# A change to a kernel

A Trainium2 kernel in raw Bass. Each change is traced through the code before it is run; then its result is given, and at the end why.

## The inputs

The reference program's inputs, by name, type and shape:

~~~text
r_dense: float32 [2048, 13]
r_sparse: int32 [2048, 26]
L0_rec_tables: float32 [26, 1250, 32]
L0_rec_lin_sparse_w: float32 [26, 1250]
L0_rec_lin_dense_w: float32 [13]
L0_rec_conv1_w: float32 [128, 676]
L0_rec_conv1_b: float32 [128]
L0_rec_conv2_w: float32 [128, 1664]
L0_rec_conv2_b: float32 [128]
L0_rec_cin_w: float32 [128, 1]
L0_rec_cin_b: float32 [1]
L0_rec_W1: float32 [845, 1024]
L0_rec_b1: float32 [1024]
L0_rec_W2: float32 [1024, 512]
L0_rec_b2: float32 [512]
L0_rec_W3: float32 [512, 256]
L0_rec_b3: float32 [256]
L0_rec_deep_w: float32 [256, 1]
L0_rec_deep_b: float32 [1]
L0_rec_bias: float32 [1]
~~~

## The kernel

This version passes the check below. Parts that the changes do not touch are left out, as marked.

~~~python
from contextlib import ExitStack
import numpy as np
import concourse.bass as bass
from concourse import mybir
F32 = mybir.dt.float32
F32R = mybir.dt.float32r
I32 = mybir.dt.int32
ALU = mybir.AluOpType
ACT = mybir.ActivationFunctionType
AX_X = mybir.AxisListType.X
P = 128
B, M, V, D, ND = 2048, 26, 1250, 32, 13
ROW = D + 1
TILES = B // P
STEP_D = 8
STEPS = D // STEP_D
Q = STEP_D // 2
COLS = STEP_D * P
CHUNK = 512
H = 64
PAIRS = M // 2
K1 = 3
NU = PAIRS + K1
F1N, F2N, F3N = 1024, 512, 256
KD = 7
DEEP_ROWS = M * ROW + ND
LAST_E = M * ROW - (KD - 1) * P
LAST_K = LAST_E + ND
X_LOADS = 2 * (KD + 1)
X_LOADED_AT = range(F1N // P, F1N // P + 4)
GROUPS = B // CHUNK
QUARTER = P // 4
PAIR_ROWS = ((1, slice(QUARTER, 3 * QUARTER)), (0, slice(0, QUARTER)), (0, slice(3 * QUARTER, P)))
# ... lines 34 to 36 left out
LAYER_ROWS = (KD, F1N // P, F2N // P)
HIDDEN = (F1N + F2N) // P
assert len(ACCS) % 2 == 0
PER_GROUP = 16
ORDER = [0, 1, 2, 3, 8, 4, 5, 9, 6, 7, 10, 11, 12]
BY_PE = (3, 4, 6, 7, 9, 10)
assert sorted(ORDER) == list(range(PAIRS))
BY_DMA = tuple(n for n in range(PAIRS) if n not in BY_PE)
STEP_WORK = (
# ... lines 46 to 49 left out
    ("first", 0),
    ("of_this", (0, 1, 2)),
    ("fill", (6, 7)),
    ("first", 1),
    ("fill", (9, 10)),
    ("of_this", (3, 4, 5, 6, 7)),
# ... lines 56 to 65 stand in the diff
        fills = [use for use in fills if not is_k(use)]
    if ahead == 0 or sl != SL_DEEP:
        fills = [use for use in fills if not is_d(use)]
    return fills
def is_k(use):
# ... lines 71 to 77 left out
assert all(group_of(BY_PE[i]) != group_of(BY_PE[i + 1]) for i in range(0, len(BY_PE), 2))
def fill_at(sl, use, ahead):
    return sum(len(step_fills(i, ahead)) for i in range(sl)) + step_fills(sl, ahead).index(use)
def before(place, ahead):
    past = [(-1, use) for use in step_fills(STEPS - 1, 1)]
    here = [(sl, use) for sl in range(STEPS) for use in step_fills(sl, ahead)]
    return (past + here)[len(past) + place - SLOTS]
TILE_FILLS = sum(len(step_fills(sl, 1)) for sl in range(STEPS))
assert TILE_FILLS % SLOTS == 0 and PRO_FILLS % SLOTS == 0
# ... lines 87 to 92 stand in the diff
    free = [r for r in rows if r not in pairs]
    for h in range(M):
# ... lines 95 to 101 stand in the diff
            return ctx.enter_context(nc.sbuf_tensor(name, shape, dt))
        def pb(name, shape, dt=F32):
            return ctx.enter_context(nc.psum_tensor(name, shape, dt))
        def sem(name):
            return ctx.enter_context(nc.semaphore(name))
        dense_rows = sb("dense_rows", [ND, B])
        x_hi = sb("x_hi", [P, KD, CHUNK], F32R)
        x_lo = sb("x_lo", [P, KD, CHUNK], F32R)
# ... lines 110 to 113 left out
        lin_sum = sb("lin_sum", [P, TILES])
# ... lines 115 to 128 left out
        IDX_N = TILES * M
        def at_start(n, first_col, pattern, **sizes):
            return sum2[:, first_col:first_col + n].rearrange(pattern, **sizes)
        raw_idx = at_start(IDX_N, 0, "p (t m) -> p t m", m=M).bitcast(I32)
        field_base = at_start(IDX_N, IDX_N, "p (t m) -> p t m", m=M).bitcast(I32)
        wrapped = at_start(IDX_N, 2 * IDX_N, "p (t m) -> p t m", m=M)
# ... lines 135 to 139 left out
        idx_all = sc("idx_all", [P, TILES, M], I32)
        idx_stage = sc("idx_stage", [P, M], I32)
        emb = sc("emb", [P, M, ROW])
        deep_t = sc("deep_t", [P, KD, P])
        deep_halves = sc("deep_halves", [P, 2, KD, P], F32R)
        sel = sc("sel", [P, NU, P], F32R)
        w1s = sc("w1s", [P, K1, P])
        w2s = sc("w2s", [P, PAIRS, H])
        sq = [sc(f"sq{k}", [P, COLS]) for k in range(K1)]
# ... lines 149 to 156 stand in the diff
        x0t = [sc(f"x0t{i}", [P, CHUNK], F32R) for i in range(STEPS)]
        xk = [sc(f"xk{i}", [P, COLS]) for i in range(2)]
        r1 = sc("r1", [P, STEPS + 1, CHUNK])
        r2 = sc("r2", [P, STEPS + 1, CHUNK])
        cin.close()
        w_hi.append(sb("w_hi1", [P, F1N // P, P], F32R))
        w_lo.append(sb("w_lo1", [P, F1N // P, P], F32R))
# ... lines 164 to 166 left out
        h3 = sb("h3", [P, F3N // P, B])
        bc = [pb(f"bc{i}", [P, COLS]) for i in range(SLOTS)]
        xn = pb("xn", [P, CHUNK])
        y2 = pb("y2", [P, CHUNK])
# ... lines 171 to 177 stand in the diff
        w2_loaded = sem("w2_loaded")
        deep_loaded = sem("deep_loaded")
        end_loaded = sem("end_loaded")
        w_loaded = [sem(f"w_loaded{i}") for i in range(2)]
        iota_done = sem("iota_done")
        idx_step = sem("idx_step")
        w1_step = sem("w1_step")
        pads_cleared = sem("pads_cleared")
        sel_rounded = sem("sel_rounded")
        bias_summed = sem("bias_summed")
# ... lines 188 to 200 stand in the diff
        squared = sem("squared")
        multiplied = sem("multiplied")
        contracted = sem("contracted")
        k_contracted = sem("k_contracted")
# ... lines 205 to 222 left out
        ALL_STEPS = TILES * STEPS
        def filled_by(t, sl, use, ahead):
            return t * TILE_FILLS + (PRO_FILLS + fill_at(sl, use, ahead) + 1)
        def slot_of(sl, use, ahead):
            return fill_at(sl, use, ahead) % SLOTS
# ... lines 228 to 237 left out
        GATHERED = 16 * M
        DEEP_N = len(DEEP_PARTS)
        FOLDS = 2
        SUMS = STEPS - 1 + FOLDS
        def over_tiles(eng, tile):
            tile(0, True, 2)
            with eng.Fori(1, TILES - 2) as t:
                tile(t, False, 2)
            tile(TILES - 2, False, 1)
            tile(TILES - 1, False, 0)
        N_ACC = len(ACCS)
        def over_groups(eng, group):
            group(0, True, False)
# ... lines 251 to 271 stand in the diff
                sp.dma_start(bias2[H * c:H * c + H, :], conv2_b[H:2 * H].rearrange("(p o) -> p o", o=1)).then_inc(w2_loaded, 16)
            for dst, src in ((dense_rows[:, :], dense_t),
                             (bd1[:, :], b1), (bd2[:, :], b2), (bd3[:, :], b3)):
                sp.dma_start(dst, src).then_inc(deep_loaded, 16)
            for dst, src in ((wdo[:, :], deep_w),
                             (cw1[0:H, :], cin_w[0:H, :]), (cw1[H:P, :], cin_w[0:H, :]),
                             (cw2[0:H, :], cin_w[H:2 * H, :]),
                             (cw2[H:P, :], cin_w[H:2 * H, :]),
                             (cwd[:, :], lin_dense.rearrange("(p o) -> p o", o=1)),
                             (sc3[:, :], scalars)):
                sp.dma_start(dst, src).then_inc(end_loaded, 16)
            def load_weights(a):
                layer, m = ACCS[a]
                sp.dma_start(w_raw[a % 2][:, 0:LAYER_ROWS[layer], :], (W1, W2, W3)[layer][m]).then_inc(w_loaded[a % 2], 16)
            for a in range(2):
                load_weights(a)
            sp.wait_ge(dense_lowered, 2)
            for i in range(2):
                cols = slice(i * COLS, (i + 1) * COLS)
                sp.dma_start(dense_halves[0, :, cols], dense_hi[i].bitcast(F32)).then_inc(dense_dumped, 16)
                sp.dma_start(dense_halves[1, :, cols], dense_lo[i].bitcast(F32)).then_inc(dense_dumped, 16)
            def hold():
                sp.sem_inc(sp_held, 1)
            def dump(t):
                sp.wait_ge(deep_copied, t * DEEP_N + DEEP_N)
                hold()
                sp.dma_start(x0_rows[bass.ds(t, 1), 0:(KD - 1) * P, :].rearrange("t (k p) b -> p (t k) b", p=P),
                             deep_t[:, 0:KD - 1, :]).then_inc(dumped, 16)
# ... lines 300 to 326 stand in the diff
                    for k in range(KD):
                        rows = P if k < KD - 1 else LAST_E
                        src = x0_halves[bass.ds(g * (CHUNK // P), CHUNK // P), i, k * P:k * P + rows, :]
                        loads.append((x[0:rows, k, :].bitcast(F32).rearrange("p (t b) -> p t b", b=P),
                                      src.rearrange("t p b -> p t b")))
                    loads.append((x[LAST_E:LAST_K, KD - 1, :].bitcast(F32), dense_halves[i, :, bass.ds(g * CHUNK, CHUNK)]))
                for dst, src in loads[part * X_LOADS // parts:(part + 1) * X_LOADS // parts]:
                    sp.dma_start(dst, src).then_inc(x_loaded, 16)
            def spread_by_dma(t, sl, i):
                for f, parts in PAIR_ROWS:
                    first = (2 * ORDER[BY_DMA[i]] + f) * ROW + sl * STEP_D
                    row = x0_rows[bass.ds(t, 1), first:first + STEP_D, :].rearrange("t d b -> t (d b)")
                    sp.dma_start(xb[i][parts, :], row.to_broadcast([parts.stop - parts.start, COLS])).then_inc(spread[i], 16)
            def tile(t, is_first, ahead):
                for sl in range(STEPS):
                    s = t * STEPS + sl
                    for i, n in enumerate(BY_DMA):
                        if not (is_first and sl == 0):
                            sp.wait_ge(contracted, contracted_by(s - 1, n))
                            hold()
# ... lines 347 to 358 stand in the diff
                        sp.wait_ge(dense_dumped, 64)
# ... lines 360 to 373 stand in the diff
                    if not (is_last and a + 2 >= N_ACC):
                        sp.wait_ge(w_low, g * N_ACC + (a + 1))
                        hold()
                        load_weights((a + 2) % N_ACC)
                    if a in X_LOADED_AT and not is_last:
                        if a == X_LOADED_AT[0]:
                            sp.wait_ge(acc_ready, g * N_ACC + F1N // P)
                            hold()
                        load_x(g + 1, a - X_LOADED_AT[0], len(X_LOADED_AT))
            over_groups(sp, deep_group)
            sp.wait_ge(row_ready, 1)
            sp.dma_start(out.rearrange("(g n) -> g n", n=CHUNK),
                         orow[0:32 * (GROUPS - 1) + 1:32, :]).then_inc(stored, 16)
            sp.wait_ge(stored, 16)
        @block.gpsimd
        def _(pool):
            nc.gpsimd.iota(field_base, [[0, TILES], [V, M]], base=0, channel_multiplier=0).then_inc(iota_done, 1)
            for x in x0t:
                nc.gpsimd.memset(x[:, :].bitcast(F32), 0.0).then_inc(pads_cleared, 1)
            def hold():
                pool.sem_inc(pool_held, 1)
# ... lines 395 to 407 stand in the diff
                pool.wait_ge(read, s * each + each)
                if sl > 1:
                    pool.wait_ge(step, t * SUMS + (sl - 1))
                nc.gpsimd.tensor_tensor(total, r[:, 0, :] if sl == 1 else total, r[:, sl, :], ALU.add).then_inc(step, 1)
                if sl == STEPS - 1:
                    pool.wait_ge(step, t * SUMS + (STEPS - 1))
                    nc.gpsimd.tensor_tensor(total[:, 0:2 * P], total[:, 0:2 * P], total[:, 2 * P:4 * P], ALU.add).then_inc(step, 1)
# ... lines 415 to 492 stand in the diff
                for sl in range(STEPS):
                    s = t * STEPS + sl
                    start = is_first and sl == 0
                    for n in range(PAIRS):
                        if n == 0:
                            dve.wait_ge(xk_made, s * 2 + 2)
                        if n in BY_PE:
                            dve.wait_ge(filled, filled_by(t, sl, n, ahead))
                            if not start:
                                dve.wait_ge(contracted, contracted_by(s - 1, n))
                            x = bc[slot_of(sl, n, ahead)]
                        else:
                            i = BY_DMA.index(n)
                            dve.wait_ge(spread[i], s * (16 * len(PAIR_ROWS)) + 16 * len(PAIR_ROWS))
# ... lines 507 to 516 stand in the diff
            def deep_group(g, is_first, is_last):
                for a in range(N_ACC):
                    if not (is_last and a == N_ACC - 1):
                        lower_w(g, a + 1)
                    if a < HIDDEN:
                        dve.wait_ge(h_high, g * HIDDEN + (a + 1))
                        nc.vector.tensor_tensor(h_lo[:, a, :], h_raw[a % 2][:, :], h_hi[:, a, :], ALU.subtract).then_inc(h_low, 1)
            over_groups(dve, deep_group)
        @block.tensor
        def _(pe):
            def turn_deep(slot, ks):
                rows = emb[:, :, :].rearrange("p m e -> p (m e)")
                for at, k in enumerate(ks):
                    n = min(P, M * ROW - k * P)
                    last = nc.tensor.transpose(bc[slot][0:n, at * P:(at + 1) * P], rows[:, k * P:k * P + n], idf[:, :])
                last.then_inc(filled, 1)
            def spread_pair(n, slot, x):
                for c in range(2):
                    first = H * c + (H // 2) * group_of(n)
                    rows = slice(first, first + H // 2)
                    last = nc.tensor.matmul(bc[slot][:, c * CHUNK:(c + 1) * CHUNK], sel[rows, ORDER[n], :], x[rows, :],
                                            start=True, stop=True)
                last.then_inc(filled, 1)
            def spread_sum(k, slot, x):
                for c in range(2):
                    rows = slice(H * c, H * c + H)
                    last = nc.tensor.matmul(bc[slot][:, c * CHUNK:(c + 1) * CHUNK], sel[rows, PAIRS + k, :], x[rows, :],
                                            start=True, stop=True)
                last.then_inc(filled, 1)
            def contract_k(c):
                cols = slice(c * CHUNK, (c + 1) * CHUNK)
                for k in range(K1):
                    last = nc.tensor.matmul(xn[:, :], w1s[:, k, :], sq[k][:, cols], start=(k == 0), stop=(k == K1 - 1))
                last.then_inc(k_contracted, 1)
            def contract(n):
                src = product(n)
                for c in range(2):
                    last = nc.tensor.matmul(y2[H * c:H * c + H, :], w2s[:, ORDER[n], :], src[:, c * CHUNK:(c + 1) * CHUNK],
                                            start=(n == 0), stop=(n == PAIRS - 1))
                last.then_inc(contracted, 1)
            def slot_free(t, sl, use, is_first, ahead):
                place = fill_at(sl, use, ahead)
                if is_first and place < SLOTS:
                    pe.wait_ge(squared, place + 1)
                    return
                at, held = before(place, ahead)
                s = t * STEPS + at
# ... lines 564 to 567 left out
                else:
                    pe.wait_ge(deep_rounded, t * DEEP_N + (DEEP_N + held[1] + 1))
            def fill(t, sl, use, ahead):
                slot = slot_of(sl, use, ahead)
                s = t * STEPS + sl
                if is_product(use):
                    spread_pair(use, slot, x0t[sl])
                elif is_k(use):
                    if use[1] == 0:
                        pe.wait_ge(x0_loaded[(sl + 1) % 2], (t * (STEPS // 2) + ((sl + 1) // 2 + 1)) * (16 * ROW_LOADS))
# ... lines 578 to 595 stand in the diff
            contract_k(1)
            pe.wait_ge(w2_loaded, W2_LOADED)
            def add_term(w, x, start=False, stop=False):
                for g in range(GROUPS):
                    last = nc.tensor.matmul(xn[32 * g:32 * g + 1, 0:CHUNK], w, x[:, g * CHUNK:(g + 1) * CHUNK],
                                            start=start, stop=stop, skip_group_check=True)
                return last
# ... lines 603 to 608 left out
            def tile(t, is_first, ahead):
                for sl in range(STEPS):
                    s = t * STEPS + sl
                    start = is_first and sl == 0
                    final = ahead == 0 and sl == STEPS - 1
                    there = step_fills(sl, ahead)
                    for kind, what in STEP_WORK:
                        if kind == "fill":
                            uses = [use for use in what if use in there]
                            for use in uses:
                                if is_product(use):
                                    slot_free(t, sl, use, is_first, ahead)
# ... lines 621 to 624 left out
                        elif kind == "of_last" and not start:
# ... lines 626 to 628 left out
                            if final:
                                pe.wait_ge(xn_read, ALL_STEPS * 2)
                                pe.wait_ge(end_loaded, END_LOADED)
                                pe.wait_ge(lin_done, TILES)
# ... lines 633 to 640 left out
                        elif kind == "first" and not final:
                            if what == 0:
                                pe.wait_ge(squared, squared_by(s, K1 - 1))
                            pe.wait_ge(xn_read, s * 2 + (2 + what))
                            contract_k(what)
                    if final:
                        pe.wait_ge(r1_step, TILES * SUMS)
# ... lines 648 to 652 left out
            def deep_group(g, is_first, is_last):
                for a, (layer, m) in enumerate(ACCS):
# ... lines 655 to 658 left out
                    rows = LAYER_ROWS[layer]
                    for k in range(rows):
                        part = x_tile(k) if layer == 0 else slice(0, P)
                        if layer == 0:
                            hi, lo, at = x_hi, x_lo, k
                            if m == 0 and k == 0:
                                pe.wait_ge(x_loaded, g * (16 * X_LOADS) + 16 * X_LOADS)
                        else:
                            hi, lo, at = h_hi, h_lo, (layer - 1) * (F1N // P) + k
                            if m == 0:
                                pe.wait_ge(h_high, g * HIDDEN + (at + 1))
                                pe.wait_ge(h_low, g * HIDDEN + (at + 1))
                        for i, (w, x) in enumerate(((w_hi, hi), (w_lo, hi), (w_hi, lo))):
                            last = nc.tensor.matmul(bc[a % 2][:, 0:CHUNK], w[a % 2][part, k, :], x[part, at, :],
                                                    start=(k == 0 and i == 0), stop=(k == rows - 1 and i == 2))
                    last.then_inc(acc_ready, 1)
            over_groups(pe, deep_group)
            pe.wait_ge(r2_step, TILES * SUMS)
            add_term(cw2[:, :], sum2)
            pe.wait_ge(act_done, GROUPS * N_ACC)
            for k in range(F3N // P):
                last = add_term(wdo[:, k:k + 1], h3[:, k, :], stop=(k == F3N // P - 1))
            last.then_inc(out_ready, 1)
        @block.scalar
        def _(act):
            act.wait_ge(sel_loaded, SEL_LOADED)
            for i in range(2):
                half = slice(i * NU // 2, (i + 1) * NU // 2)
                nc.scalar.activation(sel[:, half, :], hp[i][:, :].rearrange("p (u o) -> p u o", o=P), ACT.Copy).then_inc(sel_rounded, 1)
            act.wait_ge(deep_loaded, DEEP_LOADED)
            for i in range(2):
                nc.scalar.activation(dense_hi[i], dense_rows[:, i * COLS:(i + 1) * COLS], ACT.Copy).then_inc(dense_rounded, 1)
            act.wait_ge(w1_loaded, W1_LOADED)
            nc.scalar.activation(xk[0][:, 0:1], bias1[:, :], ACT.Sigmoid)
            def upper_w(g, a):
                act.wait_ge(w_loaded[a % 2], weights_by(g, a))
# ... lines 695 to 717 stand in the diff
                cols = slice(c * CHUNK, (c + 1) * CHUNK)
                nc.scalar.activation(xk[slot][0:H, cols], xn[0:H, :], ACT.Sigmoid, bias=bias1[0:H, :])
                nc.scalar.activation(xk[slot][H:P, cols], xn[0:H, :], ACT.Sigmoid, bias=bias1[0:H, :]).then_inc(xk_made, 1)
                nc.scalar.activation(r1[H * c:H * c + H, sl, :], xn[H:P, :], ACT.Sigmoid, bias=bias1[H:P, :]).then_inc(xn_read, 1)
            def read_y2(s, sl):
# ... lines 723 to 732 stand in the diff
            for c in range(2):
                act.wait_ge(k_contracted, c + 1)
                read_xn(0, 0, c)
            act.wait_ge(w2_loaded, W2_LOADED)
            def tile(t, is_first, ahead):
                for sl in range(STEPS):
                    s = t * STEPS + sl
                    start = is_first and sl == 0
                    there = step_fills(sl, ahead)
                    for kind, what in STEP_WORK:
                        if kind == "fill":
                            for use in what:
                                if is_k(use) and use in there:
                                    act.wait_ge(filled, filled_by(t, sl, use, ahead))
                                    act.wait_ge(k_contracted, k_contracted_by(s - 1, 1))
# ... lines 748 to 754 stand in the diff
                            if sl == STEPS - 1 and not is_first:
# ... lines 756 to 761 stand in the diff
                                if sl == STEPS - 1:
                                    act.wait_ge(r1_step, t * SUMS + 1)
                                if sl == 1 and not is_first:
                                    act.wait_ge(r1_step, t * SUMS - (SUMS - (STEPS - 1)))
                            read_xn((sl + 1) % 2, (sl + 1) % STEPS, what)
            over_tiles(act, tile)
            read_y2(ALL_STEPS - 1, STEPS - 1)
            act.wait_ge(r1_step, TILES * SUMS)
            act.wait_ge(r2_step, TILES * SUMS)
            def deep_group(g, is_first, is_last):
                for a, (layer, m) in enumerate(ACCS):
                    base = g * N_ACC
                    if not (is_last and a == N_ACC - 1):
                        if not (is_first and a == 0):
                            act.wait_ge(acc_ready, base + a)
                        upper_w(g, a + 1)
                    act.wait_ge(acc_ready, base + (a + 1))
                    bias = (bd1, bd2, bd3)[layer][:, m:m + 1]
                    if a >= HIDDEN:
                        nc.scalar.activation(h3[:, m, bass.ds(g * CHUNK, CHUNK)], bc[a % 2][:, 0:CHUNK], ACT.Tanh,
                                             bias=bias).then_inc(act_done, 1)
                    else:
                        if not (is_first and a < 2):
                            act.wait_ge(h_low, g * HIDDEN + (a - 1))
                        nc.scalar.activation(h_raw[a % 2][:, :], bc[a % 2][:, 0:CHUNK], ACT.Tanh, bias=bias).then_inc(act_done, 1)
                        act.wait_ge(act_done, base + (a + 1))
                        nc.scalar.activation(h_hi[:, a, :], h_raw[a % 2][:, :], ACT.Copy).then_inc(h_high, 1)
# ... lines 789 to 791 left out
            rows = slice(0, 32 * (GROUPS - 1) + 1)
            nc.scalar.activation(orow[rows, :], xn[rows, :], ACT.Identity, bias=bias_out[rows, :]).then_inc(row_ready, 1)
def kernel(r_dense, r_sparse, L0_rec_tables, L0_rec_lin_sparse_w, L0_rec_lin_dense_w, L0_rec_conv1_w,
# ... lines 795 to 799 left out
    f = np.asarray
    table = np.concatenate([f(L0_rec_tables).reshape(M * V, D), f(L0_rec_lin_sparse_w).reshape(M * V, 1)], axis=1)
    conv1 = f(L0_rec_conv1_w)
    w1t = np.concatenate([conv1.T, np.zeros((1, P), np.float32)])
    row_a = np.full((P, K1), M * M)
    row_b = np.full((P, K1), M * M)
    select = np.zeros((2, 2, PER_GROUP, 2, NU, P), np.float32)
    for (k, p), (h, m) in feature_pairs().items():
        row_a[p, k] = h * M + m
        if m != h:
            row_b[p, k] = m * M + h
# ... lines 811 to 816 left out
    by_field = conv1.reshape(P, M, M)
    by_pair = f(L0_rec_conv2_w)[H:].reshape(H, H, PAIRS, 2)
    w2 = np.stack([by_pair[:, p % H, :, second_of_pair(p)].T for p in range(P)])
    deep1 = np.zeros((KD * P, F1N), np.float32)
    deep1[:M * ROW].reshape(M, ROW, F1N)[:, :D] = f(L0_rec_W1)[:M * D].reshape(M, D, F1N)
    deep1[M * ROW:DEEP_ROWS] = f(L0_rec_W1)[M * D:]
    def by_tile(w):
        return w.reshape(-1, P, w.shape[1] // P, P).transpose(2, 1, 0, 3)
# ... lines 825 to 831 stand in the diff
        "W1": by_tile(deep1), "b1": f(L0_rec_b1).reshape(-1, P).T, "W2": by_tile(f(L0_rec_W2)), "b2": f(L0_rec_b2).reshape(-1, P).T, "W3": by_tile(f(L0_rec_W3)),
        "b3": f(L0_rec_b3).reshape(-1, P).T, "deep_w": f(L0_rec_deep_w).reshape(-1, P).T,
        "select": select.reshape(P, NU, P), "ident_f": np.eye(P, dtype=np.float32),
    }
    nc = _bacc.Bacc("TRN2", target_bir_lowering=False, num_devices=1)
    arrays, args = {}, []
    for name, a in ins.items():
        a = np.ascontiguousarray(a)
        arrays[name] = a
        args.append(nc.dram_tensor(name, a.shape, _mybir.dt.from_np(a.dtype), kind="ExternalInput").ap())
    args.append(nc.dram_tensor("result", (B,), _mybir.dt.float32, kind="ExternalOutput").ap())
    build(nc, *args)
    r = _run(nc, [arrays], core_ids=[0])
    return r.results[0]["result"]
~~~

## The check

Each version is built for the chip and then run in the instruction-level simulator with its race detector on. The run must end, and the outputs must be finite and agree with the reference within bounds. A version can fail by a data race, a semaphore race, a deadlock, NaN or inf, wrong values, a read of memory that it has not written, or a refusal by the build. The simulator fills memory that was never written with NaN and refuses most reads of bytes that still belong to an earlier tile.

## Change 1, to the kernel above

~~~diff
--- before.py
+++ after.py
@@ -56,10 +56,11 @@
 )
 LEFT = STEP_WORK[1][1]
 SL_DEEP = 1
-DEEP_PARTS = range(0, 3), range(3, 5), range(5, KD)
+DEEP_PARTS = range(0, 3), range(3, KD - 1), range(KD - 1, KD)
 SLOTS = 3
 PRO_FILLS = 6
 DUMPS = 2
+HALF_DUMPS = 3
 def step_fills(sl, ahead):
     fills = [use for kind, what in STEP_WORK if kind == "fill" for use in what]
     if ahead == 0 and sl == STEPS - 1:
@@ -87,6 +88,8 @@
 AHEAD = 8, 16, 23
 assert AHEAD[-1] <= M
 ROW_LOADS = 4
+FIRST_FIELDS = range(0, 12), range(12, 24), range(24, M)
+assert all((ks[-1] + 1) * P <= (fields[-1] + 1) * ROW for ks, fields in zip(DEEP_PARTS, FIRST_FIELDS[:-1]))
 def feature_pairs():
     rows = [(k, p) for k in range(K1) for p in range(P)]
     pairs = {(0, h): (h, h) for h in range(M)}
@@ -95,7 +98,7 @@
         for m in range(h + 1, M):
             pairs[free.pop(0)] = (h, m)
     return pairs
-def build(nc, table, sparse, dense_t, lin_dense, pair_a, pair_b, diag_a, diag_b, w2rows, conv1_b, conv2_b,
+def build(nc, table, sparse, dense_t, lin_dense, pair_a, pair_b, diag_ab, w2rows, conv1_b, conv2_b,
           cin_w, scalars, W1, b1, W2, b2, W3, b3, deep_w, select, ident_f, out):
     with ExitStack() as ctx:
         def sb(name, shape, dt=F32):
@@ -149,8 +152,7 @@
         hp = [sc(f"hp{i}", [P, COLS]) for i in range(len(BY_PE))]
         xb_all = sc("xb", [P, len(BY_DMA) * COLS])
         xb = [xb_all[:, i * COLS:(i + 1) * COLS] for i in range(len(BY_DMA))]
-        da = xb_all[0:M, 0:M * P]
-        db = xb_all[0:M, M * P:2 * M * P]
+        diag_w = xb_all[0:M, 0:2 * M * P]
         diag = xb_all[0:M, 2 * M * P:(2 * M + 1) * P]
         dense_hi = [hp[2 + i][0:ND, :].bitcast(F32R) for i in range(2)]
         dense_lo = [hp[4 + i][0:ND, :].bitcast(F32R) for i in range(2)]
@@ -171,7 +173,7 @@
         x0_rows = nc.dram_tensor("x0_rows", (TILES, M * ROW, P), F32, kind="Internal").ap()
         dense_halves = nc.dram_tensor("dense_halves", (2, ND, B), F32, kind="Internal").ap()
         x0_halves = nc.dram_tensor("x0_halves", (TILES, 2, M * ROW, P), F32, kind="Internal").ap()
-        idx_loaded = sem("idx_loaded")
+        idx_loaded = [sem(f"idx_loaded{i}") for i in range(2)]
         ident_loaded = sem("ident_loaded")
         sel_loaded = sem("sel_loaded")
         w1_loaded = sem("w1_loaded")
@@ -188,13 +190,17 @@
         idx_staged = sem("idx_staged")
         pool_held = sem("pool_held")
         sp_held = sem("sp_held")
+        act_held = sem("act_held")
+        first_gathered = [sem(f"first_gathered{i}") for i in range(len(DEEP_PARTS))]
         gathered = sem("gathered")
         lin_done = sem("lin_done")
         x0_loaded = [sem(f"x0_loaded{i}") for i in range(2)]
         deep_rounded = sem("deep_rounded")
         deep_lowered = sem("deep_lowered")
+        first_halves = sem("first_halves")
         halves_dumped = sem("halves_dumped")
         deep_copied = sem("deep_copied")
+        first_rows = sem("first_rows")
         dumped = sem("dumped")
         spread = [sem(f"spread{i}") for i in range(len(BY_DMA))]
         filled = sem("filled")
@@ -251,21 +257,34 @@
             with eng.Fori(1, GROUPS - 1) as g:
                 group(g, False, False)
             group(GROUPS - 1, False, True)
+        def rows_of(ks):
+            return slice(0, LAST_E if ks[-1] == KD - 1 else P)
         def x_tile(k):
             return slice(0, LAST_K if k == KD - 1 else P)
         def weights_by(g, a):
             return g * (16 * N_ACC // 2) + 16 * (a // 2 + 1)
         block = ctx.enter_context(nc.Block())
-        IDENT_LOADED, SEL_LOADED, W1_LOADED, W2_LOADED, DEEP_LOADED, END_LOADED = 16, 32, 80, 48, 64, 112
+        IDENT_LOADED, SEL_LOADED, W1_LOADED, W2_LOADED, DEEP_LOADED, END_LOADED = 16, 32, 64, 48, 64, 112
+        FIRST_HALVES, FIRST_ROWS = 80, 48
+        def load_rows(eng, t, sl, c):
+            first = sl * STEP_D + c * Q
+            for half in range(2):
+                rows = x0_halves[bass.ds(t, 1), half, :, :].rearrange("t (m e) b -> (t m) e b", e=ROW)
+                start = H * c + half
+                eng.dma_start(x0t[sl][start:start + 2 * M:2, :].bitcast(F32),
+                              rows[:, first:first + Q, :].rearrange("m d b -> m (d b)")).then_inc(x0_loaded[sl % 2], 16)
+        W1_STEPS = 6
         @block.sync
         def _(sp):
-            sp.dma_start(raw_idx, sparse.rearrange("(t p) m -> p t m", p=P)).then_inc(idx_loaded, 16)
+            idx = sparse.rearrange("(t p) m -> p t m", p=P)
+            for i, ts in enumerate((slice(0, 1), slice(1, TILES))):
+                sp.dma_start(raw_idx[:, ts, :], idx[:, ts, :]).then_inc(idx_loaded[i], 16)
             sp.dma_start(idf[:, :], ident_f).then_inc(ident_loaded, 16)
             for i in range(2):
                 half = slice(i * NU // 2, (i + 1) * NU // 2)
                 sp.dma_start(hp[i][:, :].rearrange("p (u o) -> p u o", o=P), select[:, half, :]).then_inc(sel_loaded, 16)
             for dst, src in ((bias1[:, :], conv1_b.rearrange("(p o) -> p o", o=1)), (w1a, pair_a), (w1b, pair_b),
-                             (da, diag_a), (db, diag_b)):
+                             (diag_w, diag_ab)):
                 sp.dma_start(dst, src).then_inc(w1_loaded, 16)
             sp.dma_start(w2s[:, :, :], w2rows).then_inc(w2_loaded, 16)
             for c in range(2):
@@ -300,27 +319,30 @@
                 sp.dma_start(x0_rows[bass.ds(t, 1), (KD - 1) * P:M * ROW, :].rearrange("t p b -> p (t b)"),
                              deep_t[0:LAST_E, KD - 1, :]).then_inc(dumped, 16)
             def await_dump(t):
-                sp.wait_ge(dumped, t * (16 * DUMPS) + 16 * DUMPS)
+                sp.wait_ge(dumped, t * (16 * DUMPS))
                 hold()
             def dump_halves(t):
-                sp.wait_ge(deep_lowered, t * 2 + 2)
+                sp.wait_ge(deep_lowered, t * DEEP_N + DEEP_N)
                 hold()
                 for i in range(2):
                     sp.dma_start(x0_halves[bass.ds(t, 1), i, 0:(KD - 1) * P, :].rearrange("t (k p) b -> p (t k) b", p=P),
                                  deep_halves[:, i, 0:KD - 1, :].bitcast(F32)).then_inc(halves_dumped, 16)
-                    sp.dma_start(x0_halves[bass.ds(t, 1), i, (KD - 1) * P:M * ROW, :].rearrange("t p b -> p (t b)"),
-                                 deep_halves[0:LAST_E, i, KD - 1, :].bitcast(F32)).then_inc(halves_dumped, 16)
-            def await_halves(t):
-                sp.wait_ge(halves_dumped, t * (32 * DUMPS) + 32 * DUMPS)
+                sp.dma_start(x0_halves[bass.ds(t, 1), :, (KD - 1) * P:M * ROW, :].rearrange("t i p b -> p (t i) b"),
+                             deep_halves[0:LAST_E, :, KD - 1, :].bitcast(F32)).then_inc(halves_dumped, 16)
+            def dump_first(part):
+                sp.wait_ge(deep_lowered, part + 1)
                 hold()
-            def load_rows(t, sl):
-                for half in range(2):
-                    rows = x0_halves[bass.ds(t, 1), half, :, :].rearrange("t (m e) b -> (t m) e b", e=ROW)
-                    for c in range(2):
-                        first = sl * STEP_D + c * Q
-                        start = H * c + half
-                        sp.dma_start(x0t[sl][start:start + 2 * M:2, :].bitcast(F32),
-                                     rows[:, first:first + Q, :].rearrange("m d b -> m (d b)")).then_inc(x0_loaded[sl % 2], 16)
+                k, k_end = DEEP_PARTS[part][0], DEEP_PARTS[part][-1] + 1
+                if k_end < KD:
+                    for i in range(2):
+                        sp.dma_start(x0_halves[0, i, k * P:k_end * P, :].rearrange("(k p) b -> p k b", p=P),
+                                     deep_halves[:, i, k:k_end, :].bitcast(F32)).then_inc(first_halves, 16)
+                    sp.dma_start(x0_rows[0, k * P:k_end * P, :].rearrange("(k p) b -> p k b", p=P),
+                                 deep_t[:, k:k_end, :]).then_inc(first_rows, 16)
+                else:
+                    sp.dma_start(x0_halves[0, :, k * P:M * ROW, :].rearrange("i p b -> p i b"),
+                                 deep_halves[0:LAST_E, :, k, :].bitcast(F32)).then_inc(first_halves, 16)
+                    sp.dma_start(x0_rows[0, k * P:M * ROW, :], deep_t[0:LAST_E, k, :]).then_inc(first_rows, 16)
             def load_x(g, part, parts):
                 loads = []
                 for i, x in enumerate((x_hi, x_lo)):
@@ -347,12 +369,6 @@
                         spread_by_dma(t, sl, i)
                         if i == 2 and sl == SL_DEEP + 1 and ahead > 0:
                             dump_halves(t + 1)
-                        if i == 3 and sl == SL_DEEP + 1 and ahead > 0:
-                            await_halves(t + 1)
-                        if i == 3 and (sl < 2 or ahead > 0):
-                            if is_first and sl == 0:
-                                sp.wait_ge(filled, PRO_FILLS)
-                            load_rows(t + (sl + 2) // STEPS, (sl + 2) % STEPS)
                     if sl == SL_DEEP and ahead > 0:
                         dump(t + 1)
                     if sl == 2 and ahead == 0:
@@ -360,14 +376,16 @@
                         load_x(0, 0, 1)
                 if ahead > 0:
                     await_dump(t + 1)
-            sp.wait_ge(w1_step, 7)
-            dump_halves(0)
-            dump(0)
             sp.wait_ge(pads_cleared, STEPS)
-            await_halves(0)
+            for part in range(DEEP_N):
+                dump_first(part)
+            sp.wait_ge(first_halves, FIRST_HALVES)
+            hold()
             for sl in range(2):
-                load_rows(0, sl)
-            await_dump(0)
+                load_rows(sp, 0, sl, 0)
+            sp.wait_ge(w1_step, W1_STEPS)
+            sp.wait_ge(first_rows, FIRST_ROWS)
+            hold()
             over_tiles(sp, tile)
             def deep_group(g, is_first, is_last):
                 for a in range(N_ACC):
@@ -395,13 +413,13 @@
             def stage(t):
                 hold()
                 nc.gpsimd.tensor_copy(idx_stage[:, :], idx_all[:, bass.ds(t, 1), :].rearrange("p a m -> p (a m)")).then_inc(idx_staged, 1)
-                pool.wait_ge(idx_staged, t + 1)
+                pool.wait_ge(idx_staged, t)
                 hold()
-            def gather(fields):
+            def gather(fields, landed):
                 for m in fields:
                     nc.gpsimd.indirect_dma_start(
                         out=emb[:, m, :], out_offset=None, in_=table,
-                        in_offset=bass.IndirectOffsetOnAxis(ap=idx_stage[:, m:m + 1], axis=0)).then_inc(gathered, 16)
+                        in_offset=bass.IndirectOffsetOnAxis(ap=idx_stage[:, m:m + 1], axis=0)).then_inc(landed, 16)
             def add_up(t, sl, r, step, read, each, out_sum):
                 s = t * STEPS + sl
                 total = r[:, STEPS, :]
@@ -415,78 +433,85 @@
                     pool.wait_ge(step, t * SUMS + STEPS)
                     nc.gpsimd.tensor_tensor(out_sum[:, bass.ds(t * P, P)], total[:, 0:P], total[:, P:2 * P], ALU.add).then_inc(step, 1)
             pool.wait_ge(idx_step, 4)
-            stage(0)
-            gather(range(M))
+            hold()
+            for fields, landed in zip(FIRST_FIELDS, first_gathered):
+                gather(fields, landed)
+            pool.wait_ge(idx_step, 8)
             def free_emb(t, dense_turned):
                 pool.wait_ge(filled, dense_turned)
                 pool.wait_ge(lin_done, t + 1)
                 stage(t + 1)
             free_emb(0, DEEP_N)
-            gather(range(AHEAD[2]))
+            gather(range(AHEAD[2]), gathered)
             def tile(t, is_first, ahead):
                 if ahead > 0:
-                    gather(range(AHEAD[2], M))
+                    gather(range(AHEAD[2], M), gathered)
                 if not is_first:
                     add_up(t - 1, STEPS - 1, r2, r2_step, y2_read, 1, sum2)
                 add_up(t, 1, r1, r1_step, xn_read, 2, sum1)
                 if ahead > 1:
                     free_emb(t + 1, filled_by(t, SL_DEEP, ("D", DEEP_N - 1), ahead))
-                    gather(range(AHEAD[0]))
+                    gather(range(AHEAD[0]), gathered)
                 add_up(t, 2, r1, r1_step, xn_read, 2, sum1)
                 add_up(t, 1, r2, r2_step, y2_read, 1, sum2)
                 if ahead > 1:
-                    gather(range(AHEAD[0], AHEAD[1]))
+                    gather(range(AHEAD[0], AHEAD[1]), gathered)
                 add_up(t, 3, r1, r1_step, xn_read, 2, sum1)
                 add_up(t, 2, r2, r2_step, y2_read, 1, sum2)
                 if ahead > 1:
-                    gather(range(AHEAD[1], AHEAD[2]))
+                    gather(range(AHEAD[1], AHEAD[2]), gathered)
             over_tiles(pool, tile)
             add_up(TILES - 1, STEPS - 1, r2, r2_step, y2_read, 1, sum2)
         @block.vector
         def _(dve):
-            dve.wait_ge(idx_loaded, 16)
-            nc.vector.tensor_scalar(wrapped, raw_idx, 0.0, float(V), ALU.is_lt, ALU.mult).then_inc(idx_step, 1)
-            dve.wait_ge(idx_step, 1)
-            nc.vector.tensor_tensor(wrapped, wrapped, raw_idx, ALU.add).then_inc(idx_step, 1)
-            dve.wait_ge(idx_step, 2)
-            nc.vector.tensor_scalar(wrapped, wrapped, 0.0, float(V - 1), ALU.max, ALU.min).then_inc(idx_step, 1)
-            dve.wait_ge(idx_step, 3)
-            dve.wait_ge(iota_done, 1)
-            nc.vector.tensor_tensor(idx_all[:, :, :], wrapped, field_base, ALU.add).then_inc(idx_step, 1)
+            def wrap(i, ts, made):
+                dve.wait_ge(idx_loaded[i], 16)
+                base = 4 * i
+                w = wrapped[:, ts, :]
+                nc.vector.tensor_scalar(w, raw_idx[:, ts, :], 0.0, float(V), ALU.is_lt, ALU.mult).then_inc(idx_step, 1)
+                dve.wait_ge(idx_step, base + 1)
+                nc.vector.tensor_tensor(w, w, raw_idx[:, ts, :], ALU.add).then_inc(idx_step, 1)
+                dve.wait_ge(idx_step, base + 2)
+                nc.vector.tensor_scalar(w, w, 0.0, float(V - 1), ALU.max, ALU.min).then_inc(idx_step, 1)
+                dve.wait_ge(idx_step, base + 3)
+                dve.wait_ge(iota_done, 1)
+                nc.vector.tensor_tensor(made, w, field_base[:, ts, :], ALU.add).then_inc(idx_step, 1)
+            wrap(0, slice(0, 1), idx_stage[:, :].rearrange("p (a m) -> p a m", a=1))
+            wrap(1, slice(1, TILES), idx_all[:, 1:TILES, :])
             for i in range(2):
                 dve.wait_ge(dense_rounded, i + 1)
                 nc.vector.tensor_tensor(dense_lo[i], dense_rows[:, i * COLS:(i + 1) * COLS], dense_hi[i],
                                         ALU.subtract).then_inc(dense_lowered, 1)
             dve.wait_ge(w1_loaded, W1_LOADED)
-            nc.vector.tensor_tensor(da, da, db, ALU.add).then_inc(w1_step, 1)
-            dve.wait_ge(w1_step, 1)
-            nc.vector.tensor_reduce(diag, da.rearrange("p (m o) -> p o m", o=P), AX_X, ALU.add).then_inc(w1_step, 1)
+            nc.vector.tensor_reduce(diag, diag_w.rearrange("p (o m) -> p o m", o=P), AX_X, ALU.add).then_inc(w1_step, 1)
             nc.vector.tensor_tensor(w1s[:, :, :], w1a, w1b, ALU.add).then_inc(w1_step, 1)
+            dve.wait_ge(w1_step, 2)
+            nc.vector.tensor_scalar(w1s[:, :, :], w1s[:, :, :], 0.5, None, ALU.mult).then_inc(w1_step, 1)
             dve.wait_ge(w1_step, 3)
-            nc.vector.tensor_scalar(w1s[:, :, :], w1s[:, :, :], 0.5, None, ALU.mult).then_inc(w1_step, 1)
+            nc.vector.tensor_scalar(diag, diag, -0.5, None, ALU.mult).then_inc(w1_step, 1)
             dve.wait_ge(w1_step, 4)
-            nc.vector.tensor_scalar(diag, diag, -0.5, None, ALU.mult).then_inc(w1_step, 1)
+            nc.vector.tensor_scalar(w1s[0:M, 0, :], w1s[0:M, 0, :], 4.0, None, ALU.mult).then_inc(w1_step, 1)
             dve.wait_ge(w1_step, 5)
-            nc.vector.tensor_scalar(w1s[0:M, 0, :], w1s[0:M, 0, :], 4.0, None, ALU.mult).then_inc(w1_step, 1)
-            dve.wait_ge(w1_step, 6)
             nc.vector.tensor_tensor(w1s[0:M, 0, :], w1s[0:M, 0, :], diag, ALU.add).then_inc(w1_step, 1)
             dve.wait_ge(end_loaded, END_LOADED)
             nc.vector.tensor_reduce(bias_out[:, :], sc3[:, :], AX_X, ALU.add).then_inc(bias_summed, 1)
             def sum_linear(t):
-                dve.wait_ge(gathered, t * GATHERED + GATHERED)
                 nc.vector.tensor_reduce(lin_sum[:, bass.ds(t, 1)], emb[:, 0:M, D], AX_X, ALU.add).then_inc(lin_done, 1)
-            sum_linear(0)
-            def lower_deep(t):
-                dve.wait_ge(deep_rounded, t * DEEP_N + DEEP_N)
-                for rows, ks in ((slice(0, P), slice(0, KD - 1)), (slice(0, LAST_E), slice(KD - 1, KD))):
-                    nc.vector.tensor_tensor(deep_halves[rows, 1, ks, :], deep_t[rows, ks, :],
-                                            deep_halves[rows, 0, ks, :], ALU.subtract).then_inc(deep_lowered, 1)
+            def lower_deep(ks):
+                rows, ks = rows_of(ks), slice(ks[0], ks[-1] + 1)
+                nc.vector.tensor_tensor(deep_halves[rows, 1, ks, :], deep_t[rows, ks, :],
+                                        deep_halves[rows, 0, ks, :], ALU.subtract).then_inc(deep_lowered, 1)
             def lower_w(g, a):
                 dve.wait_ge(w_high, g * N_ACC + (a + 1))
                 ks = slice(0, LAYER_ROWS[ACCS[a % N_ACC][0]])
                 nc.vector.tensor_tensor(w_lo[a % 2][:, ks, :], w_raw[a % 2][:, ks, :], w_hi[a % 2][:, ks, :],
                                         ALU.subtract).then_inc(w_low, 1)
-            lower_deep(0)
+            for i, ks in enumerate(DEEP_PARTS):
+                dve.wait_ge(deep_rounded, i + 1)
+                lower_deep(ks)
+            for i, fields in enumerate(FIRST_FIELDS):
+                dve.wait_ge(first_gathered[i], 16 * len(fields))
+            sum_linear(0)
             lower_w(0, 0)
             dve.wait_ge(dense_dumped, 64)
             def tile(t, is_first, ahead):
@@ -507,10 +532,12 @@
                             x = xb[i]
                         nc.vector.tensor_tensor(product(n)[:, :], x[:, :], xk[sl % 2][:, :], ALU.mult).then_inc(multiplied, 1)
                         if n == 3 and sl == SL_DEEP and ahead > 0:
+                            dve.wait_ge(gathered, t * GATHERED + GATHERED)
                             sum_linear(t + 1)
                         if n == 7 and sl == SL_DEEP and ahead > 0:
-                            dve.wait_ge(halves_dumped, t * (32 * DUMPS) + 32 * DUMPS)
-                            lower_deep(t + 1)
+                            dve.wait_ge(deep_rounded, t * DEEP_N + 2 * DEEP_N)
+                            for ks in DEEP_PARTS:
+                                lower_deep(ks)
             over_tiles(dve, tile)
             dve.wait_ge(r1_step, TILES * SUMS)
             dve.wait_ge(r2_step, TILES * SUMS)
@@ -578,18 +605,18 @@
                     spread_sum(use[1], slot, x0t[(sl + 1) % STEPS])
                 else:
                     if use[1] == 0:
-                        pe.wait_ge(gathered, t * GATHERED + 2 * GATHERED)
+                        pe.wait_ge(gathered, t * GATHERED + GATHERED)
                     turn_deep(slot, DEEP_PARTS[use[1]])
             pe.wait_ge(ident_loaded, IDENT_LOADED)
-            pe.wait_ge(gathered, GATHERED)
             for i, ks in enumerate(DEEP_PARTS):
+                pe.wait_ge(first_gathered[i], 16 * len(FIRST_FIELDS[i]))
                 turn_deep(i, ks)
             pe.wait_ge(sel_rounded, 2)
             pe.wait_ge(x0_loaded[0], 16 * ROW_LOADS)
             for k in range(K1):
                 pe.wait_ge(deep_rounded, k + 1)
                 spread_sum(k, k, x0t[0])
-            pe.wait_ge(w1_step, 7)
+            pe.wait_ge(w1_step, W1_STEPS)
             pe.wait_ge(squared, K1)
             contract_k(0)
             pe.wait_ge(xn_read, 1)
@@ -695,23 +722,12 @@
                 ks = slice(0, LAYER_ROWS[ACCS[a % N_ACC][0]])
                 nc.scalar.activation(w_hi[a % 2][:, ks, :], w_raw[a % 2][:, ks, :], ACT.Copy).then_inc(w_high, 1)
             upper_w(0, 0)
-            def turned_deep(slot, t, part, is_first=False):
+            def turned_deep(slot, part):
                 ks = DEEP_PARTS[part]
-                whole = len(ks) if ks[-1] < KD - 1 else len(ks) - 1
-                pieces = [(slice(0, P), ks[0], ks[0] + whole, 0)]
-                if whole < len(ks):
-                    pieces.append((slice(0, LAST_E), KD - 1, KD, whole * P))
-                if part == 0 and not is_first:
-                    act.wait_ge(dumped, t * (16 * DUMPS))
-                    act.wait_ge(halves_dumped, t * (32 * DUMPS))
-                for rows, k, k_end, at in pieces:
-                    src = bc[slot][rows, at:at + (k_end - k) * P].rearrange("p (k b) -> p k b", b=P)
-                    last = nc.scalar.activation(deep_t[rows, k:k_end, :], src, ACT.Copy)
-                last.then_inc(deep_copied, 1)
-                for rows, k, k_end, at in pieces:
-                    src = bc[slot][rows, at:at + (k_end - k) * P].rearrange("p (k b) -> p k b", b=P)
-                    last = nc.scalar.activation(deep_halves[rows, 0, k:k_end, :], src, ACT.Copy)
-                last.then_inc(deep_rounded, 1)
+                rows = rows_of(ks)
+                src = bc[slot][rows, 0:len(ks) * P].rearrange("p (k b) -> p k b", b=P)
+                nc.scalar.activation(deep_t[rows, ks[0]:ks[-1] + 1, :], src, ACT.Copy).then_inc(deep_copied, 1)
+                nc.scalar.activation(deep_halves[rows, 0, ks[0]:ks[-1] + 1, :], src, ACT.Copy).then_inc(deep_rounded, 1)
             def square(k, slot):
                 nc.scalar.activation(sq[k][:, :], bc[slot][:, :], ACT.Square).then_inc(squared, 1)
             def read_xn(slot, sl, c):
@@ -723,10 +739,13 @@
                 act.wait_ge(contracted, s * PAIRS + PAIRS)
                 nc.scalar.activation(r2[:, sl, :], y2[:, :], ACT.Sigmoid, bias=bias2[:, :]).then_inc(y2_read, 1)
             act.wait_ge(ident_loaded, IDENT_LOADED)
-            act.wait_ge(w1_step, 7)
             for i in range(DEEP_N):
                 act.wait_ge(filled, i + 1)
-                turned_deep(i, 0, i, True)
+                turned_deep(i, i)
+            act.wait_ge(first_halves, FIRST_HALVES)
+            act.sem_inc(act_held, 1)
+            for sl in range(2):
+                load_rows(act, 0, sl, 1)
             for k in range(K1):
                 act.wait_ge(filled, 3 + k + 1)
                 square(k, k)
@@ -748,7 +767,13 @@
                                     square(use[1], slot_of(sl, use, ahead))
                                 if is_d(use) and use in there:
                                     act.wait_ge(filled, filled_by(t, sl, use, ahead))
-                                    turned_deep(slot_of(sl, use, ahead), t + 1, use[1])
+                                    if use[1] == 0:
+                                        if is_first:
+                                            act.wait_ge(first_rows, FIRST_ROWS)
+                                        else:
+                                            act.wait_ge(dumped, t * (16 * DUMPS))
+                                            act.wait_ge(halves_dumped, t * (16 * HALF_DUMPS))
+                                    turned_deep(slot_of(sl, use, ahead), use[1])
                         elif kind == "of_last" and not start:
                             if sl == 1 and not is_first:
                                 act.wait_ge(r2_step, t * SUMS - (SUMS - 1))
@@ -756,6 +781,12 @@
                                 act.wait_ge(r2_step, t * SUMS - (SUMS - (STEPS - 1)))
                             read_y2(s - 1, (sl - 1) % STEPS)
                         elif kind == "first" and ("K", 0) in there:
+                            if what == 0 and (sl < 2 or ahead > 0):
+                                if sl == SL_DEEP + 1:
+                                    act.wait_ge(halves_dumped, t * (16 * HALF_DUMPS) + 16 * HALF_DUMPS)
+                                    act.sem_inc(act_held, 1)
+                                for c in range(2):
+                                    load_rows(act, t + (sl + 2) // STEPS, (sl + 2) % STEPS, c)
                             act.wait_ge(k_contracted, k_contracted_by(s, what))
                             if what == 0:
                                 act.wait_ge(multiplied, s * PAIRS + 1)
@@ -825,7 +856,7 @@
     ins = {
         "table": table, "sparse": f(r_sparse), "dense_t": f(r_dense).T, "lin_dense": f(L0_rec_lin_dense_w),
         "pair_a": w1t[row_a], "pair_b": w1t[row_b],
-        "diag_a": by_field.transpose(1, 2, 0).reshape(M, M * P), "diag_b": by_field.transpose(2, 1, 0).reshape(M, M * P),
+        "diag_ab": np.concatenate([by_field.transpose(1, 0, 2), by_field.transpose(2, 0, 1)], axis=2).reshape(M, 2 * M * P),
         "w2rows": w2, "conv1_b": f(L0_rec_conv1_b),
         "conv2_b": f(L0_rec_conv2_b), "cin_w": f(L0_rec_cin_w),
         "scalars": np.tile(np.concatenate([f(L0_rec_cin_b), f(L0_rec_deep_b), f(L0_rec_bias)]), (P, 1)),
~~~

### Trace

1. The hunks, in order.
   - `DEEP_PARTS` becomes (0-2), (3-5), (6), with `HALF_DUMPS = 3`.
   - `FIRST_FIELDS` and an assert are added.
   - `diag_a` and `diag_b` merge into `diag_ab`, held in `diag_w` inside `xb_all`.
   - `idx_loaded` becomes two semaphores. `act_held`, `first_gathered`, `first_halves` and `first_rows` are new.
   - Constants change: `W1_LOADED` 64, `W1_STEPS` 6, `FIRST_HALVES` 80, `FIRST_ROWS` 48.
   - `load_rows` now takes an engine and a `c`.
   - The SP prologue uses `dump_first`. In the tile loop SP loses `await_halves` and `load_rows`.
   - Pool: `stage(0)` is gone, and tile 0 gathers onto `first_gathered`.
   - DVE: `wrap`, a shorter w1 chain, and three `lower_deep` calls per tile.
   - PE: `gathered` waits one tile smaller, and per-part waits in the prologue.
   - ACT: simpler `turned_deep`, the w1 wait removed, row loads added.

2. Indices. `wrap(0)` makes four increments and writes `idx_stage`. Pool waits `idx_step` 4 and then gathers. `wrap(1)` has base 4 and waits 5, 6, 7. All increments come from DVE in order, so value 5 needs the first five instructions. The `wrapped` slices are disjoint. `idx_all` tile 0 is now unwritten; is it read? `stage` runs only for t >= 1, after Pool's wait for 8. `stage(1)` brings `idx_staged` to 1 and waits 1. It overwrites `idx_stage` only after `filled` 3 and `lin_done` 1, and both imply that all first gathers landed.

3. Gathers. Each gather adds 16: 12, 12 and 2 fields give 192, 192 and 32, the counts waited for. Part 0 reads emb columns 0-383, and 12 fields cover 396. Part 1 reads to 767, and 24 fields cover 792. Part 2 reads to 857, and all fields are in. Afterwards `gathered` counts from tile 1: in tile t, PE and DVE wait (t+1)*416, with t=0 giving 416 and t=14 giving 6240. A later tile's gathers start only after `filled` and `lin_done` prove the earlier ones were consumed, so no two sets mix.

4. The diagonal. `diag_w` has 26*2*128 = 6656 columns, and `diag` ends at 6784 of 7168. The host array is [26, 128, 52], the view `p (o m) -> p o m` with o=128 gives m=52, and the sum covers both orientations as before. The w1 chain: reduce 1, add 2, scale 3 after wait 2, diag scale 4 after wait 3, times four 5 after wait 4, add 6 after wait 5. Every input is ordered. Four loads make 64. SP waits 6 before any spread overwrites `xb`.

5. ACT's `wait_ge(w1_step, 7)` is removed. Does it leave a DVE read of `w1a` or `w1b` open to an ACT write? The definitions of those views are among the left-out lines. The printed run of `sc` allocations shows none of them as a view of `deep_t` or `deep_halves`. Squares into `sq` come after `first_halves` 80, which needs `deep_lowered` 3, and DVE issues that after the w1 chain. PE keeps its wait for 6 before `contract_k`. ACT's read of `bias1` follows `w1_loaded`.

6. Prologue dumps. Parts 0 and 1 give two half DMAs each and part 2 one: 5*16 = 80. Rows give 48. For part 2 both sides are [90, 2, 128]. For part 0 both are [128, 3, 128]. Rows 90-127 of k=6 are unwritten but never dumped. `deep_lowered` follows `deep_rounded`, whose activation comes after the `deep_t` copy on the same queue; the Trainium skill calls the ScalarE queue strict FIFO, so part+1 covers all sources.

7. ACT loads c=1 without naming `pads_cleared`. Could a Pool memset overlap? SP waits `pads_cleared` 4 before issuing any `dump_first`, and ACT waits for those DMAs' full 80. That closes it. The c=0 and c=1 partitions, 0-51 and 64-115, are disjoint.

8. `x0_loaded`. Each set is 4 DMAs = 64, two from SP and two from ACT in the prologue. PE waits 64 on [0], then at step 0 64 on [1], at step 1 128 on [0], at step 3 192 on [0]. ACT at step s issues set s+2, of the same parity as set s. The Trainium skill warns that two DMAs in flight on one semaphore can fill each other's count. Set s was awaited by PE before its K fill in step s-1, and ACT awaited that `filled`. The same waits put the PE reads of step s-2 from `x0t[(sl+2) % 4]` behind ACT. At step 0, `filled` 6 has been met. The loads run at steps 0-3 of tiles 0-14 and at 0-1 of tile 15, so none is missing.

9. Tile 1's rows are loaded at step 2 of tile 0 after `halves_dumped` 48. Three DMAs per tile make 48; at t=14 the wait is 720. Can this lock? SP reaches `dump_halves` after waits on step 1's products 0, 1, 2, and after `deep_lowered` 6. ACT has finished step 1's D work and `read_y2` for step 1, so those products are contracted. DVE lowers after product 7 of step 1. Nothing there awaits ACT's step 2.

10. WAR on `deep_t` and `deep_halves`. At t=0, ACT waits `first_rows` 48, with `first_halves` met earlier. At t=1 it waits `dumped` 32 and `halves_dumped` 48, exactly tile 1's dumps. The DVE wait on `halves_dumped` is gone, but `deep_rounded` (t+2)*3 comes from ACT after its own dump wait, so the order carries over. `await_dump(t+1)` waits (t+1)*32, the right base since tile 0 uses `first_rows`.

11. SP no longer waits for halves before `load_x` reads `x0_halves`. Tile 15's dump was awaited by ACT in tile 14, and its loads fed PE. SP's later `contracted` waits come behind that work, and SP itself waited `first_halves`.

12. Operands and space. `wrap` writes an I32 view of matching [P, 1, M] shape. DMA from ACT is a hardware queue, legal for plain copies, with no cast, since both sides are F32 views. Part 1 fills 384 of 1024 PSUM columns. No SBUF buffer grows.

13. Weighed: counts and shapes agree on first, middle and last tiles. The riskiest new access is ACT's row load into `x0t` against earlier PE reads and same-parity DMAs. It is closed by `act.wait_ge(filled, filled_by(t, sl, use, ahead))` on the K fills. Some doubt remains over unprinted lines. The forecast is a pass.

Verdict before the run: it passes the check (chance of passing: 86 in 100).

### Result

The version passed the check. It also gave the right result on a Trainium2 chip.

## Why change 1 passed

A near version failed with a data race:

~~~text
RaceCondition: Single-core race (core 0)
READ(deep_t) without proper synchronization with prior op WRITE(deep_t) which is Activation instruction #8, but this READ is only synchronized with Activation instructions through #7.
Prior Instruction I-5469 : ACT Activation out=[dt.float32@deep_t_set:[[896, 128], [1, 384]]] in=[dt.float32@bc0_set:[[1024, 128], [1, 384]], 0, 1, 0] func=ActivationFunctionType.Copy  update:S[deep_copied]++1
[cut]
~~~

From that version to this one:

~~~diff
--- before.py
+++ after.py
@@ -727,6 +727,6 @@
                 rows = rows_of(ks)
                 src = bc[slot][rows, 0:len(ks) * P].rearrange("p (k b) -> p k b", b=P)
+                nc.scalar.activation(deep_t[rows, ks[0]:ks[-1] + 1, :], src, ACT.Copy).then_inc(deep_copied, 1)
                 nc.scalar.activation(deep_halves[rows, 0, ks[0]:ks[-1] + 1, :], src, ACT.Copy).then_inc(deep_rounded, 1)
-                nc.scalar.activation(deep_t[rows, ks[0]:ks[-1] + 1, :], src, ACT.Copy).then_inc(deep_copied, 1)
             def square(k, slot):
                 nc.scalar.activation(sq[k][:, :], bc[slot][:, :], ACT.Square).then_inc(squared, 1)
~~~

The most fragile place is `turned_deep`. `deep_t` is written by the ACT line with `.then_inc(deep_copied, 1)`, yet its prologue readers never wait on `deep_copied`. DVE's subtract in `lower_deep` waits only `dve.wait_ge(deep_rounded, i + 1)`. `dump_first` reads `deep_t` after `deep_lowered`, and so depends on the same chain. Here the `deep_t` copy is issued first and the `deep_halves` activation, which increments `deep_rounded`, second, so `deep_rounded` covers both writes.

The near version swaps the two lines. ACT's printed instructions before it are two `sel` roundings, two `dense_hi` roundings, one Sigmoid and one `w_hi` rounding, six in all. The `deep_halves` activation is then #7 and the `deep_t` copy #8. The message says exactly that: the read is ordered only through #7, while the write is #8, from `bc0` with 384 columns, which is part 0. The reader is not named; it is likely DVE's subtract after `deep_rounded` 1.

The deciding rule comes from the message, with the code's order: a wait on an activation's increment covers that activation and the earlier activations on that engine, not a later one. The Trainium skill's page "PSUM — Partial Sum Buffer", which calls the ScalarE queue strict FIFO, agrees. The near version on a chip: not run.

The trace in hindsight. The forecast was right. Step 6 decided it: "whose activation comes after the `deep_t` copy on the same queue" is the very order that the near version reverses. Step 13 ranked ACT's row load into `x0t` as the riskiest access and did not name the `deep_t` order, though step 6 had closed it. Step 5 rested partly on left-out definitions of `w1a` and `w1b`, and step 9 on left-out entries of `STEP_WORK`. The passing run settles both doubts for the checker, and the chip run gave the right result.

To carry over. When a change lets one semaphore stand for two writes by the same engine, check that the increment sits on the later of the two, and list every reader of the first buffer that waits only on that semaphore.
